# A change to a kernel

A Trainium2 kernel in Tile for eight cores. Each change is traced through the code before it is run; then its result is given, and at the end why.

## The inputs

From the reference program:

~~~python
kernel_name = 'mk_adj_resnorm_d1_adj_r2_b98219'
_drawn_inputs = setup_float32
def setup_float32(seed: int=0):
    np.random.seed(seed)
    _w = jnp.asarray
    def _rec_inputs():
        import jax
        import jax.numpy as jnp
        _gk = jax.random.key(0)
        x = -8.776e-05 + 1 * jax.random.normal(jax.random.fold_in(_gk, 1), (10000, 128), jnp.float32)
        _a = jax.random.bernoulli(jax.random.fold_in(_gk, 2), 0.0016, (10000, 10000))
        _a = jnp.logical_or(_a, jnp.eye(10000, dtype=bool))
        _af = _a.astype(jnp.float32)
        _af = _af * jax.random.uniform(jax.random.fold_in(_gk, 3), (10000, 10000), jnp.float32, 0.05, 1)
        adj = _af
        return (x, adj)
    x, adj = _rec_inputs()
    def _L0_gnn_setup():
        import jax, jax.numpy as jnp
        import numpy as np
        N_USER = 10000
        N_ITEM = 10000
        HID = 128
        key = jax.random.key(0)
        k1, k2, k3, k4, k5, k6, k7 = jax.random.split(key, 7)
        scale = 1.0 / np.sqrt(HID)
        return {'user_feat': jax.random.normal(k1, (N_USER, HID), dtype=jnp.float32), 'item_feat': jax.random.normal(k2, (N_ITEM, HID), dtype=jnp.float32), 'adj': jax.random.uniform(k3, (N_USER, N_ITEM), dtype=jnp.float32), 'W_item': jax.random.uniform(k4, (HID, HID), dtype=jnp.float32, minval=-scale, maxval=scale), 'b_item': jax.random.uniform(k5, (HID,), dtype=jnp.float32, minval=-scale, maxval=scale), 'W_user': jax.random.uniform(k6, (HID, HID), dtype=jnp.float32, minval=-scale, maxval=scale), 'b_user': jax.random.uniform(k7, (HID,), dtype=jnp.float32, minval=-scale, maxval=scale)}
    _L0_gnn_all = _L0_gnn_setup()
    _L0_gnn_in = {k: v for k, v in _L0_gnn_all.items() if k in ('item_feat', 'W_item', 'b_item', 'W_user', 'b_user')}
    del _L0_gnn_all
    return {'x': x, 'adj': adj, 'L0_gnn_item_feat': _L0_gnn_in['item_feat'], 'L0_gnn_W_item': _L0_gnn_in['W_item'], 'L0_gnn_b_item': _L0_gnn_in['b_item'], 'L0_gnn_W_user': _L0_gnn_in['W_user'], 'L0_gnn_b_user': _L0_gnn_in['b_user']}
def setup_float32(seed=0):
    import zlib
    import numpy as np
    out = dict(_drawn_inputs(seed))
    spreads = {}
    factors = {}
    for name, (base, spread) in spreads.items():
        noise = np.random.default_rng([zlib.crc32(name.encode()), seed]).standard_normal(out[name].shape)
        drawn = base * np.exp(spread * noise) if base else spread * noise
        out[name] = jnp.asarray(drawn.astype(out[name].dtype))
    for name, factor in factors.items():
        out[name] = (out[name] * factor).astype(out[name].dtype)
    return out
def setup_inputs():
    return {k: jnp.asarray(v).astype(jnp.bfloat16) for k, v in setup_float32(0).items()}
~~~

## The kernel

This version passes the check below.

~~~python
from concourse import bass, mybir
from concourse.masks import make_identity
from concourse.replica_groups import PhysicalAddress, get_dma_mask_from_physical, logical_to_physical_core_id
BF = mybir.dt.bfloat16
F32 = mybir.dt.float32
ALU = mybir.AluOpType
ACTF = mybir.ActivationFunctionType
N = 10000
D = 128
CORES = 8
ROWS = N // CORES
CH = 2496
CW = 2512
JB = 40
TAIL = CW - 64
JR = JB // CORES
PIECES = ((0, 20), (20, JB))
def input_shard_spec():
    ax = ("core_a", "core_b", "hbm")
    return {"adj": (ax, None), "x": (ax, None)}
def kernel(tc, ins, outs):
    nc = tc.nc
    out = outs[0]
    adj, x, item = ins["adj"], ins["x"], ins["L0_gnn_item_feat"]
    pid = nc.scalar.partition_id()
    units = [(256 * u, 128) for u in range(4)] + [(1024, 113)]
    with (
        tc.sbuf_pool(name="const", bufs=1) as cp,
        tc.sbuf_pool(name="abuf", bufs=6) as apool,
        tc.sbuf_pool(name="bbuf", bufs=6) as bpool,
        tc.sbuf_pool(name="small", bufs=3) as sp,
        tc.psum_pool(name="psacc", bufs=4) as pacc,
        tc.psum_pool(name="psT", bufs=2) as ptr,
        tc.psum_pool(name="psH", bufs=2) as phh,
    ):
        wi = cp.tile([128, D], BF, name="wi")
        nc.scalar.dma_start(out=wi[:], in_=ins["L0_gnn_W_item"][:, :])
        it = cp.tile([128, JR, 2, D], BF, name="it")
        base = (pid * (64 * JR)) - (pid // 7) * 64
        base = nc.s_assert_within(base, 0, CH - 64 * JR, skip_runtime_bounds_check_because="pid <= 7: 7 * 320 - 64 == 2176")
        for b in range(4):
            nc.scalar.dma_start(
                out=it[32 * b:32 * b + 32, :, :, :].rearrange("c k p f -> c k (p f)"),
                in_=item[bass.ds(base + CH * b, 64 * JR), :].rearrange("(k c p) f -> c k (p f)", k=JR, c=32),
            )
        wu = cp.tile([128, D], BF, name="wu")
        nc.scalar.dma_start(out=wu[:], in_=ins["L0_gnn_W_user"][:, :])
        bib = cp.tile([128, D], BF, name="bib")
        nc.scalar.dma_start(
            out=bib[:], in_=ins["L0_gnn_b_item"][:].rearrange("(o f) -> o f", o=1).to_broadcast([128, D])
        )
        itt = cp.tile([128, 2, D], BF, name="itt")
        nc.gpsimd.memset(itt[:], 0.0)
        nc.scalar.dma_start(
            out=itt[120:128, :, :].rearrange("c p f -> c (p f)"),
            in_=item[N - 16:N, :].rearrange("(c p) f -> c (p f)", p=2),
        )
        bi = cp.tile([1, D], BF, name="bi")
        nc.scalar.dma_start(out=bi[:], in_=ins["L0_gnn_b_item"][:].rearrange("(o f) -> o f", o=1))
        bu = cp.tile([1, D], BF, name="bu")
        nc.scalar.dma_start(out=bu[:], in_=ins["L0_gnn_b_user"][:].rearrange("(o f) -> o f", o=1))
        xs = []
        for u, (r0, m) in enumerate(units):
            t = cp.tile([128, 2, D], BF, name=f"x{u}")
            nc.scalar.dma_start(
                out=t[0:m, :, :].rearrange("m t f -> m (t f)"),
                in_=x[r0:r0 + 2 * m, :].rearrange("(m t) f -> m (t f)", t=2),
            )
            xs.append(t)
        ident = cp.tile([128, 128], BF, name="ident")
        make_identity(nc, ident[:])
        eps = cp.tile([128, 1], F32, name="eps")
        nc.gpsimd.memset(eps[:], 1e-5)
        ones = cp.tile([1, 128], BF, name="ones")
        nc.gpsimd.memset(ones[:], 1.0)
        tmask = cp.tile([1, 128], BF, name="tmask")
        nc.gpsimd.memset(tmask[:], 0.0)
        nc.gpsimd.memset(tmask[:, 120:128], 1.0)
        def transposed(dst, src, k):
            p = ptr.tile([128, 4, 128], BF, name="ptr")
            nc.tensor.transpose(p[:, 0, 0:k], src, ident[0:k, 0:k])
            nc.scalar.copy(dst, p[:, 0, 0:k])
        wiT = cp.tile([128, D], BF, name="wiT")
        transposed(wiT[:], wi[:], 128)
        mine = cp.tile([128, JR, 2, D], BF, name="mine")
        hall = cp.tile([128, CORES, JR, 2, D], BF, name="hall")
        itf, minef = it[:].rearrange("p k t f -> p (k t) f"), mine[:].rearrange("p k t f -> p (k t) f")
        for a, n in ((0, 4), (4, 4), (8, 2)):
            p = ptr.tile([128, 4, 128], BF, name="ptr")
            for i in range(n):
                nc.tensor.transpose(p[:, i, :], itf[:, a + i, :], ident[:])
            itT = sp.tile([128, 4, 128], BF, name="itT")
            nc.scalar.copy(itT[:, 0:n, :], p[:, 0:n, :])
            ph = phh.tile([128, 4, D], F32, name="ph")
            for i in range(n):
                nc.tensor.matmul(ph[:, i, :], lhsT=itT[:, i, :], rhs=wiT[:], start=True, stop=True)
            made = nc.vector.tensor_tensor(
                out=minef[:, a:a + n, :], in0=ph[:, 0:n, :], in1=bib[:, None, :].to_broadcast([128, n, D]), op=ALU.add
            )
        with tc.collective(replica_groups=[list(range(CORES))], shared_outs=[hall[:]], sems=1) as cc:
            (recv,) = cc.sems
            cc.remote_dma_broadcast_einops(
                hall[:].rearrange("p r k t f -> p r (k t f)"),
                mine[:].rearrange("p k t f -> p (k t f)"),
                remote_sem=recv, repeat="R p f -> S p R f",
            )
            cc.wait_inc(recv, 16, acquire=[hall[:]])
        ittT = cp.tile([128, 2, D], BF, name="ittT")
        ht = cp.tile([128, 2, D], BF, name="ht")
        p = ptr.tile([128, 4, 128], BF, name="ptr")
        for i in range(2):
            nc.tensor.transpose(p[:, i, :], itt[:, i, :], ident[:])
        nc.scalar.copy(ittT[:], p[:, 0:2, :])
        ph = phh.tile([128, 4, D], F32, name="ph")
        for i in range(2):
            nc.tensor.matmul(ph[:, i, :], lhsT=ittT[:, i, :], rhs=wiT[:], start=True, stop=False)
            nc.tensor.matmul(ph[:, i, :], lhsT=tmask[:], rhs=bi[:], start=False, stop=True)
        nc.scalar.copy(ht[:], ph[:, 0:2, :])
        wuT = cp.tile([128, D], BF, name="wuT")
        transposed(wuT[:], wu[:], 128)
        xT = []
        for u, (r0, m) in enumerate(units):
            for t in range(2):
                d = cp.tile([128, 128], BF, name=f"xT{u}_{t}")
                transposed(d[:, 0:m], xs[u][0:m, t, :], m)
                xT.append(d)
        send = [cp.tile([128, 2, D], BF, name=f"send{u}") for u in range(len(units))]
        gathered = [cp.tile([128, CORES - 1, 2, D], BF, name=f"gathered{u}") for u in range(len(units))]
        def weight(j, par):
            if j == JB - 1:
                return ht[:, par, :]
            r, k = (j // JR, j % JR) if j < 35 else (CORES - 1, j - 34)
            return hall[:, r, k, par, :]
        tiles = [(u, t) for u in range(len(units)) for t in range(2)]
        state = {}
        def load_and_transpose(n):
            u, t = tiles[n]
            r0, m = units[u]
            full = m // 32
            rest = m - 32 * full
            Bs = []
            for j0, j1 in PIECES:
                c0, c1 = 64 * j0, min(64 * j1, CW)
                A = apool.tile([128, 4, 1280], BF, name="A")
                if rest:
                    nc.gpsimd.memset(A[:, full, :], 0.0)
                for b in range(4):
                    src = adj[r0:r0 + 2 * m, CH * b + c0:CH * b + c1].rearrange("(m t) c -> t m c", t=2)[t]
                    d = nc.sync.dma_start(
                        out=A[32 * b:32 * b + 32, 0:full, 0:c1 - c0],
                        in_=src[0:32 * full, :].rearrange("(g i) c -> i g c", i=32),
                    )
                    if n == 1 and j0 == 0 and b == 0:
                        tc.add_manual_dep(
                            d.ins, made.ins.name,
                            mybir.DependencyInfo(mybir.DependencyClass.Sync, mybir.DependencyReason.DATA),
                            reason="all-gather first",
                        )
                    if rest:
                        nc.sync.dma_start(
                            out=A[32 * b:32 * b + rest, full, 0:c1 - c0], in_=src[32 * full:m, :]
                        )
                B = bpool.tile([128, 20, 128, 2], BF, name="B")
                A32 = A[:].bitcast(F32)
                B32 = B[:].bitcast(F32).rearrange("p j r o -> p j (r o)")
                jn = min(j1, JB - 1) - j0
                nc.vector.transpose(
                    out=B32[:, 0:jn, :].rearrange("p j (g i) -> p g j i", g=4),
                    in_=A32[:, :, 0:32 * jn].rearrange("p g (j c) -> p g j c", c=32),
                )
                if j1 == JB:
                    nc.vector.transpose(
                        out=B32[:, jn, :].rearrange("p (g i) -> p g i", g=4),
                        in_=A32[:, :, (TAIL - c0) // 2:(TAIL - c0) // 2 + 32],
                    )
                Bs.append(B)
            acc = pacc.tile([128, D], F32, name="acc")
            nc.tensor.matmul(acc[0:m, :], lhsT=xT[n][:, 0:m], rhs=wuT[:], start=True, stop=False)
            nc.tensor.matmul(acc[0:m, :], lhsT=ones[:, 0:m], rhs=bu[:], start=False, stop=False)
            for (j0, j1), B in zip(PIECES, Bs):
                for j in range(j0, j1):
                    for par in range(2):
                        nc.tensor.matmul(
                            acc[0:m, :], lhsT=B[:, j - j0, 0:m, par], rhs=weight(j, par),
                            start=False, stop=(j == JB - 1 and par == 1),
                        )
            state[n] = acc
        def finish(n):
            u, t = tiles[n]
            m = units[u][1]
            acc = state.pop(n)
            y = sp.tile([128, D], F32, name="y")
            nc.vector.scalar_tensor_tensor(
                out=y[0:m, :], in0=acc[0:m, :], scalar=0.0, in1=xs[u][0:m, t, :], op0=ALU.max, op1=ALU.add
            )
            st = sp.tile([128, 6], F32, name="st")
            nc.vector.bn_stats(out=st[0:m, :], in_=y[0:m, :])
            mv = sp.tile([128, 2], F32, name="mv")
            nc.vector.bn_aggr(out=mv[0:m, :], in_=st[0:m, :])
            sd = sp.tile([128, 1], F32, name="sd")
            nc.scalar.activation(sd[0:m, :], mv[0:m, 1:2], ACTF.Sqrt, bias=eps[0:m, :])
            rs = sp.tile([128, 1], F32, name="rs")
            nc.vector.reciprocal(rs[0:m, :], sd[0:m, :])
            nc.vector.tensor_scalar(
                out=send[u][0:m, t, :], in0=y[0:m, :], scalar1=mv[0:m, 0:1], scalar2=rs[0:m, :],
                op0=ALU.subtract, op1=ALU.mult,
            )
        with tc.manual_schedule(engines={mybir.EngineType.DVE}):
            done = 0
            for n in range(len(tiles)):
                load_and_transpose(n)
                lag = 2 if n < 6 else 1
                while done <= n - lag:
                    finish(done)
                    done += 1
            while done < len(tiles):
                finish(done)
                done += 1
        def store(engine, r, u, src):
            r0, m = units[u]
            engine.dma_start(
                out=out[r * ROWS + r0:r * ROWS + r0 + 2 * m, :].rearrange("(m t) f -> m (t f)", t=2),
                in_=src.rearrange("m t f -> m (t f)"),
            )
        with tc.collective(
            replica_groups=[list(range(CORES))], shared_outs=[g[:] for g in gathered], sems=len(units)
        ) as cc:
            for arm in tc.SwitchCoreId([mybir.EngineType.Pool], n=256):
                rank = arm.logical % CORES
                root = logical_to_physical_core_id(arm.logical - rank, arm.node_id_4)
                dst = PhysicalAddress.from_phys(root, node_id=arm.node_id_4)
                me = int(arm) % 128
                if rank == 0:
                    cc.wait_entry_barrier(synchronizes=[g[:] for g in gathered])
                for u, (r0, m) in enumerate(units):
                    if rank:
                        cc.remote_dma(
                            gathered[u][0:m, rank - 1, :, :].rearrange("m t f -> m (t f)"),
                            send[u][0:m, :, :].rearrange("m t f -> m (t f)"),
                            remote_sem=cc.sems[u], pid=dst.pnc, routing_id=dst.rid,
                            dma_engine_mask=get_dma_mask_from_physical(me, root),
                        )
                    else:
                        store(nc.gpsimd, 0, u, send[u][0:m, :, :])
                        total = 0
                        for r in range(1, CORES):
                            p = logical_to_physical_core_id(arm.logical + r, arm.node_id_4)
                            total += bin(get_dma_mask_from_physical(p, root)).count("1")
                        cc.wait_inc(cc.sems[u], total, acquire=[gathered[u][:]])
                        for r in range(1, CORES):
                            store(nc.gpsimd, r, u, gathered[u][0:m, r - 1, :, :])
~~~

## The check

Each version is built for the chip and then run in the instruction-level simulator with its race detector on. The run must end, and the outputs must be finite and agree with the reference within bounds. A version can fail by a data race, a semaphore race, a deadlock, NaN or inf, wrong values, a read of memory that it has not written, or a refusal by the build. The simulator fills memory that was never written with NaN and refuses most reads of bytes that still belong to an earlier tile. Tile gives a tile its slot at its first write; tiles of one tag take their slots in the order in which the code first writes them, while other ready work may be reordered; a deadlock over slots is found when the kernel is built.

## Change 1, to the kernel above

~~~diff
--- before.py
+++ after.py
@@ -8,7 +8,8 @@
 N = 10000
 D = 128
 CORES = 8
-ROWS = N // CORES
+ROWS = 1280
+ROWS0 = N - 7 * ROWS
 CH = 2496
 CW = 2512
 JB = 40
@@ -16,72 +17,66 @@
 JR = JB // CORES
 PIECES = ((0, 20), (20, JB))
 def input_shard_spec():
-    ax = ("core_a", "core_b", "hbm")
-    return {"adj": (ax, None), "x": (ax, None)}
+    return {}
 def kernel(tc, ins, outs):
     nc = tc.nc
     out = outs[0]
     adj, x, item = ins["adj"], ins["x"], ins["L0_gnn_item_feat"]
-    pid = nc.scalar.partition_id()
-    units = [(256 * u, 128) for u in range(4)] + [(1024, 113)]
+    pid = nc.sync.partition_id()
+    apid = nc.scalar.partition_id()
+    gpid = nc.gpsimd.partition_id()
+    def first_row(p):
+        r = p * ROWS - ((p + 7) // 8) * (ROWS - ROWS0)
+        return nc.s_assert_within(r, 0, N - ROWS, skip_runtime_bounds_check_because="p <= 7: 7 * 1280 - 240 == 8720")
+    row0, grow0 = first_row(pid), first_row(gpid)
+    units = [(256 * u, 128) for u in range(5)]
+    LAST0 = (ROWS0 - 1024) // 2
     with (
         tc.sbuf_pool(name="const", bufs=1) as cp,
-        tc.sbuf_pool(name="abuf", bufs=6) as apool,
         tc.sbuf_pool(name="bbuf", bufs=6) as bpool,
         tc.sbuf_pool(name="small", bufs=3) as sp,
         tc.psum_pool(name="psacc", bufs=4) as pacc,
         tc.psum_pool(name="psT", bufs=2) as ptr,
         tc.psum_pool(name="psH", bufs=2) as phh,
     ):
-        wi = cp.tile([128, D], BF, name="wi")
-        nc.scalar.dma_start(out=wi[:], in_=ins["L0_gnn_W_item"][:, :])
         it = cp.tile([128, JR, 2, D], BF, name="it")
-        base = (pid * (64 * JR)) - (pid // 7) * 64
+        base = (apid * (64 * JR)) - (apid // 7) * 64
         base = nc.s_assert_within(base, 0, CH - 64 * JR, skip_runtime_bounds_check_because="pid <= 7: 7 * 320 - 64 == 2176")
         for b in range(4):
             nc.scalar.dma_start(
                 out=it[32 * b:32 * b + 32, :, :, :].rearrange("c k p f -> c k (p f)"),
                 in_=item[bass.ds(base + CH * b, 64 * JR), :].rearrange("(k c p) f -> c k (p f)", k=JR, c=32),
             )
-        wu = cp.tile([128, D], BF, name="wu")
-        nc.scalar.dma_start(out=wu[:], in_=ins["L0_gnn_W_user"][:, :])
+        wi = cp.tile([128, D], BF, name="wi")
+        nc.gpsimd.dma_start(out=wi[:], in_=ins["L0_gnn_W_item"][:, :])
+        ident = cp.tile([128, 128], BF, name="ident")
+        make_identity(nc, ident[:])
         bib = cp.tile([128, D], BF, name="bib")
-        nc.scalar.dma_start(
+        nc.gpsimd.dma_start(
             out=bib[:], in_=ins["L0_gnn_b_item"][:].rearrange("(o f) -> o f", o=1).to_broadcast([128, D])
         )
         itt = cp.tile([128, 2, D], BF, name="itt")
-        nc.gpsimd.memset(itt[:], 0.0)
-        nc.scalar.dma_start(
-            out=itt[120:128, :, :].rearrange("c p f -> c (p f)"),
-            in_=item[N - 16:N, :].rearrange("(c p) f -> c (p f)", p=2),
-        )
+        nc.vector.memset(itt[:], 0.0)
+        eps = cp.tile([128, 1], F32, name="eps")
+        nc.vector.memset(eps[:], 1e-5)
+        ones = cp.tile([1, 128], BF, name="ones")
+        nc.vector.memset(ones[:], 1.0)
+        tmask = cp.tile([1, 128], BF, name="tmask")
+        nc.vector.memset(tmask[:], 0.0)
+        nc.vector.memset(tmask[:, 120:128], 1.0)
+        wu = cp.tile([128, D], BF, name="wu")
         bi = cp.tile([1, D], BF, name="bi")
-        nc.scalar.dma_start(out=bi[:], in_=ins["L0_gnn_b_item"][:].rearrange("(o f) -> o f", o=1))
         bu = cp.tile([1, D], BF, name="bu")
-        nc.scalar.dma_start(out=bu[:], in_=ins["L0_gnn_b_user"][:].rearrange("(o f) -> o f", o=1))
-        xs = []
-        for u, (r0, m) in enumerate(units):
-            t = cp.tile([128, 2, D], BF, name=f"x{u}")
-            nc.scalar.dma_start(
-                out=t[0:m, :, :].rearrange("m t f -> m (t f)"),
-                in_=x[r0:r0 + 2 * m, :].rearrange("(m t) f -> m (t f)", t=2),
-            )
-            xs.append(t)
-        ident = cp.tile([128, 128], BF, name="ident")
-        make_identity(nc, ident[:])
-        eps = cp.tile([128, 1], F32, name="eps")
-        nc.gpsimd.memset(eps[:], 1e-5)
-        ones = cp.tile([1, 128], BF, name="ones")
-        nc.gpsimd.memset(ones[:], 1.0)
-        tmask = cp.tile([1, 128], BF, name="tmask")
-        nc.gpsimd.memset(tmask[:], 0.0)
-        nc.gpsimd.memset(tmask[:, 120:128], 1.0)
+        xall = cp.tile([128, len(units), 2, D], BF, name="xall")
+        xs = [xall[:, u, :, :] for u in range(len(units))]
         def transposed(dst, src, k):
             p = ptr.tile([128, 4, 128], BF, name="ptr")
             nc.tensor.transpose(p[:, 0, 0:k], src, ident[0:k, 0:k])
             nc.scalar.copy(dst, p[:, 0, 0:k])
         wiT = cp.tile([128, D], BF, name="wiT")
-        transposed(wiT[:], wi[:], 128)
+        p = ptr.tile([128, 4, 128], BF, name="ptr")
+        nc.tensor.transpose(p[:, 0, :], wi[:], ident[:])
+        nc.vector.tensor_copy(wiT[:], p[:, 0, :])
         mine = cp.tile([128, JR, 2, D], BF, name="mine")
         hall = cp.tile([128, CORES, JR, 2, D], BF, name="hall")
         itf, minef = it[:].rearrange("p k t f -> p (k t) f"), mine[:].rearrange("p k t f -> p (k t) f")
@@ -90,7 +85,7 @@
             for i in range(n):
                 nc.tensor.transpose(p[:, i, :], itf[:, a + i, :], ident[:])
             itT = sp.tile([128, 4, 128], BF, name="itT")
-            nc.scalar.copy(itT[:, 0:n, :], p[:, 0:n, :])
+            nc.vector.tensor_copy(itT[:, 0:n, :], p[:, 0:n, :])
             ph = phh.tile([128, 4, D], F32, name="ph")
             for i in range(n):
                 nc.tensor.matmul(ph[:, i, :], lhsT=itT[:, i, :], rhs=wiT[:], start=True, stop=True)
@@ -99,12 +94,34 @@
             )
         with tc.collective(replica_groups=[list(range(CORES))], shared_outs=[hall[:]], sems=1) as cc:
             (recv,) = cc.sems
-            cc.remote_dma_broadcast_einops(
-                hall[:].rearrange("p r k t f -> p r (k t f)"),
-                mine[:].rearrange("p k t f -> p (k t f)"),
-                remote_sem=recv, repeat="R p f -> S p R f",
-            )
-            cc.wait_inc(recv, 16, acquire=[hall[:]])
+            for arm in tc.SwitchCoreId([mybir.EngineType.Pool], n=256):
+                rank, me = arm.logical % CORES, int(arm) % 128
+                phys = [logical_to_physical_core_id(arm.logical - rank + r, arm.node_id_4) for r in range(CORES)]
+                by_mask = {}
+                for q in phys:
+                    by_mask.setdefault(get_dma_mask_from_physical(me, q), []).append(q)
+                total = 0
+                for mask, targets in sorted(by_mask.items()):
+                    dsts = []
+                    for q in targets:
+                        a = PhysicalAddress.from_phys(q, node_id=arm.node_id_4)
+                        dsts.append(bass.Dst(hall[:, rank, :, :, :].rearrange("p k t f -> p (k t f)"), rid=a.rid, pnc=a.pnc, write_sem=recv.sem))
+                        total += bin(mask).count("1")
+                    cc.remote_dma_fused([
+                        bass.RemoteDMATransfer(dma_engine_mask=mask, srcs=[mine[:].rearrange("p k t f -> p (k t f)")], dsts=dsts)
+                    ])
+                cc.wait_inc(recv, total, acquire=[hall[:]])
+        nc.gpsimd.dma_start(out=wu[:], in_=ins["L0_gnn_W_user"][:, :])
+        nc.gpsimd.dma_start(
+            out=itt[120:128, :, :].rearrange("c p f -> c (p f)"),
+            in_=item[N - 16:N, :].rearrange("(c p) f -> c (p f)", p=2),
+        )
+        nc.gpsimd.dma_start(out=bi[:], in_=ins["L0_gnn_b_item"][:].rearrange("(o f) -> o f", o=1))
+        nc.gpsimd.dma_start(out=bu[:], in_=ins["L0_gnn_b_user"][:].rearrange("(o f) -> o f", o=1))
+        nc.gpsimd.dma_start(
+            out=xall[:].rearrange("m u t f -> m u (t f)"),
+            in_=x[bass.ds(grow0, ROWS), :].rearrange("(u m t) f -> m u (t f)", m=128, t=2),
+        )
         ittT = cp.tile([128, 2, D], BF, name="ittT")
         ht = cp.tile([128, 2, D], BF, name="ht")
         p = ptr.tile([128, 4, 128], BF, name="ptr")
@@ -133,46 +150,56 @@
             return hall[:, r, k, par, :]
         tiles = [(u, t) for u in range(len(units)) for t in range(2)]
         state = {}
-        def load_and_transpose(n):
+        abufs = [cp.tile([128, 4, 1280], BF, name=f"A{i}") for i in range(6)]
+        def load(dst, u, t, c0, c1, n=128):
+            ds = []
+            for b in range(4):
+                src = adj[bass.ds(row0 + units[u][0], 256), CH * b + c0:CH * b + c1].rearrange("(m t) c -> t m c", t=2)[t]
+                if n == 128:
+                    o, src = dst[32 * b:32 * b + 32, :, :], src.rearrange("(g i) c -> i g c", i=32)
+                else:
+                    o, src = dst[32 * b:32 * b + n, 0, :], src[0:n, :]
+                ds.append(nc.sync.dma_start(out=o, in_=src))
+            return ds
+        def load_and_transpose(n, between):
             u, t = tiles[n]
-            r0, m = units[u]
-            full = m // 32
-            rest = m - 32 * full
+            m = 128
             Bs = []
-            for j0, j1 in PIECES:
-                c0, c1 = 64 * j0, min(64 * j1, CW)
-                A = apool.tile([128, 4, 1280], BF, name="A")
-                if rest:
-                    nc.gpsimd.memset(A[:, full, :], 0.0)
-                for b in range(4):
-                    src = adj[r0:r0 + 2 * m, CH * b + c0:CH * b + c1].rearrange("(m t) c -> t m c", t=2)[t]
-                    d = nc.sync.dma_start(
-                        out=A[32 * b:32 * b + 32, 0:full, 0:c1 - c0],
-                        in_=src[0:32 * full, :].rearrange("(g i) c -> i g c", i=32),
-                    )
-                    if n == 1 and j0 == 0 and b == 0:
-                        tc.add_manual_dep(
-                            d.ins, made.ins.name,
-                            mybir.DependencyInfo(mybir.DependencyClass.Sync, mybir.DependencyReason.DATA),
-                            reason="all-gather first",
-                        )
-                    if rest:
-                        nc.sync.dma_start(
-                            out=A[32 * b:32 * b + rest, full, 0:c1 - c0], in_=src[32 * full:m, :]
-                        )
+            for pi, (j0, j1) in enumerate(PIECES):
+                A = abufs[(2 * n + pi) % len(abufs)]
                 B = bpool.tile([128, 20, 128, 2], BF, name="B")
                 A32 = A[:].bitcast(F32)
                 B32 = B[:].bitcast(F32).rearrange("p j r o -> p j (r o)")
-                jn = min(j1, JB - 1) - j0
-                nc.vector.transpose(
-                    out=B32[:, 0:jn, :].rearrange("p j (g i) -> p g j i", g=4),
-                    in_=A32[:, :, 0:32 * jn].rearrange("p g (j c) -> p g j c", c=32),
-                )
-                if j1 == JB:
+                cuts = [(j0, j1)] if n < 8 else [(j0, j0 + 10), (j0 + 10, j1)]
+                for a, e in cuts:
+                    c0, c1 = 64 * a, min(64 * e, CW)
+                    dst = A[:, :, c0 - 64 * j0:c1 - 64 * j0]
+                    if u < len(units) - 1:
+                        ds = load(dst, u, t, c0, c1)
+                        if n == 1 and j0 == 0:
+                            tc.add_manual_dep(
+                                ds[0].ins, made.ins.name,
+                                mybir.DependencyInfo(mybir.DependencyClass.Sync, mybir.DependencyReason.DATA),
+                                reason="all-gather first",
+                            )
+                    else:
+                        with tc.If(pid == 0) as cmp:
+                            load(dst, u, t, c0, c1, LAST0)
+                        with cmp.Else():
+                            load(dst, u, t, c0, c1)
+                for a, e in cuts:
+                    q0, q1 = a - j0, min(e, JB - 1) - j0
                     nc.vector.transpose(
-                        out=B32[:, jn, :].rearrange("p (g i) -> p g i", g=4),
-                        in_=A32[:, :, (TAIL - c0) // 2:(TAIL - c0) // 2 + 32],
+                        out=B32[:, q0:q1, :].rearrange("p j (g i) -> p g j i", g=4),
+                        in_=A32[:, :, 32 * q0:32 * q1].rearrange("p g (j c) -> p g j c", c=32),
                     )
+                    if e == JB:
+                        o = (TAIL - 64 * j0) // 2
+                        nc.vector.transpose(
+                            out=B32[:, q1, :].rearrange("p (g i) -> p g i", g=4), in_=A32[:, :, o:o + 32]
+                        )
+                if pi == 0:
+                    between()
                 Bs.append(B)
             acc = pacc.tile([128, D], F32, name="acc")
             nc.tensor.matmul(acc[0:m, :], lhsT=xT[n][:, 0:m], rhs=wuT[:], start=True, stop=False)
@@ -207,21 +234,15 @@
             )
         with tc.manual_schedule(engines={mybir.EngineType.DVE}):
             done = 0
-            for n in range(len(tiles)):
-                load_and_transpose(n)
-                lag = 2 if n < 6 else 1
-                while done <= n - lag:
+            def finish_upto(k):
+                nonlocal done
+                while done <= k:
                     finish(done)
                     done += 1
-            while done < len(tiles):
-                finish(done)
-                done += 1
-        def store(engine, r, u, src):
-            r0, m = units[u]
-            engine.dma_start(
-                out=out[r * ROWS + r0:r * ROWS + r0 + 2 * m, :].rearrange("(m t) f -> m (t f)", t=2),
-                in_=src.rearrange("m t f -> m (t f)"),
-            )
+            for n in range(len(tiles)):
+                load_and_transpose(n, lambda: finish_upto(n - 1 if n >= 7 else -1))
+                finish_upto(n - 2)
+            finish_upto(len(tiles) - 1)
         with tc.collective(
             replica_groups=[list(range(CORES))], shared_outs=[g[:] for g in gathered], sems=len(units)
         ) as cc:
@@ -241,11 +262,18 @@
                             dma_engine_mask=get_dma_mask_from_physical(me, root),
                         )
                     else:
-                        store(nc.gpsimd, 0, u, send[u][0:m, :, :])
+                        k = m if u < len(units) - 1 else LAST0
+                        nc.gpsimd.dma_start(
+                            out=out[r0:r0 + 2 * k, :].rearrange("(m t) f -> m (t f)", t=2),
+                            in_=send[u][0:k, :, :].rearrange("m t f -> m (t f)"),
+                        )
                         total = 0
                         for r in range(1, CORES):
                             p = logical_to_physical_core_id(arm.logical + r, arm.node_id_4)
                             total += bin(get_dma_mask_from_physical(p, root)).count("1")
                         cc.wait_inc(cc.sems[u], total, acquire=[gathered[u][:]])
-                        for r in range(1, CORES):
-                            store(nc.gpsimd, r, u, gathered[u][0:m, r - 1, :, :])
+                        nc.gpsimd.dma_start(
+                            out=out[ROWS0:, :].rearrange("(r q) f -> r q f", q=ROWS)[:, r0:r0 + 2 * m, :]
+                            .rearrange("r (m t) f -> m r (t f)", t=2),
+                            in_=gathered[u][:].rearrange("m r t f -> m r (t f)"),
+                        )
~~~

### Trace

1. The diff, in order.
 - `ROWS` becomes 1280 and `ROWS0 = N - 7*ROWS` = 1040. `input_shard_spec` returns `{}`.
 - Partition ids are read on sync, scalar and gpsimd. `first_row` gives `row0` and `grow0`. There are five units of 128, and `LAST0` = 8.
 - Pool `abuf` is dropped. The `wi`/`bib` loads move to gpsimd and small memsets to VectorE. `x{u}` becomes `xall`.
 - The `wiT` and `itT` copies out of PSUM move to VectorE.
 - The broadcast becomes `remote_dma_fused` per core arm, waiting for a computed `total`. The `wu`, `itt`, `bi`, `bu` and `xall` loads follow it on gpsimd.
 - `abufs` are six const tiles. Loads use `row0`, unit 4 sits in `tc.If`/`Else`, and pieces of n >= 8 are cut in two.
 - `finish` is moved through `between`. Output stores have new row ranges.

2. Are the row ranges exact? For p = 0, (0+7)//8 = 0, so the row is 0. For p = 1, 1280 - 240 = 1040. For p = 4, 5120 - 240 = 4880. For p = 7, 8960 - 240 = 8720, and 8720 + 1280 = 10000. The assertion's bound N - ROWS is 8720. The largest adjacency window starts at 8720 + 1024 = 9744 and ends at 10000. Core 0 owns 0 to 1040, and its `xall` reads rows 0 to 1280, which exist in the unsharded x. The ranges partition N.

3. Space: six A tiles of 4*1280*2 = 10240 bytes replace six pool slots of the same size, and `xall` is 5*512 bytes, as the five old tiles were. There is no growth to add.

4. Early setup. `itt[:]` is set on VectorE before the gpsimd DMA into partitions 120:128, a tracked overlap of one tile. `tensor_copy` reads bf16 from PSUM into SBUF; the Trainium skill's PSUM page allows VectorE PSUM reads of any dtype at element alignment. `ident`, `wi`, `it` and `bib` are each written before their readers under the same names. `wu`, `bi`, `bu` and `xall` are allocated early, but every consumer comes after their DMAs in code. These close.

5. Does the gpsimd wait create a cycle? `mine` depends on `it` (scalar DMA), `wi`, `bib`, PE transposes and VectorE copies, none of which needs a load behind `cc.wait_inc`. The PE work that does, from `ittT` onward, is written after the `mine` matmuls. VectorE may transpose A tiles until its six B slots fill; B of n = 3 needs the matmuls of n = 0, which need `hall`, whose sender needs only earlier VectorE work. The dependency `made.ins.name` holds n = 1 loads behind `made`, and `made` needs no A tile. No cycle is found.

6. Semaphore count. Each arm sends its `mine` into slot `rank` of all eight cores, itself included: `hall[:, rank, ...]` at the destination. `by_mask` groups the eight targets, and every target lands in exactly one transfer, so each core's eight slots are written once. `total` adds `bin(mask).count("1")` per target, over mask(me, q). What arrives is the sum over senders of mask(q, me). Do these agree? The old wait was 16 for eight sources. The mask function's body is not printed, so equality rests on the popcount being symmetric between pairs; the printed lines show no disagreement. `recv` has one wait on each core and is used nowhere else. Left open as a residual risk.

7. Entry into the first collective: must a receiver be ready? `hall` has no earlier local writer or reader, and the wait acquires `hall[:]`. The explicit `wait_entry_barrier` in the second collective is only on rank 0, which sends nothing; senders there call `remote_dma` without one. `remote_dma_fused` is likewise called on all ranks, each of which sends. No printed line gives a fault.

8. A tiles. Index (2n+pi)%6: n = 0 uses 0, 1; n = 4 uses 2, 3; n = 8 uses 4, 5; n = 9 uses 0, 1. The parity follows pi, so even tiles always hold 1280 columns and odd ones 2512 - 1280 = 1232. On core 0 the last unit writes only partitions 32b to 32b+8 of group 0. Is anything read unwritten? Tiles 4 and 5 were filled by n = 2 and 5, tiles 0 and 1 by n = 0, 3 and 6, all four groups over these columns. The rest is old finite data of the same tile, not another tile's.

9. Does the stale data reach an output? Group 0, i in 0..7 transposes into B rows 0..7, which are output rows 0..7 of `acc`; the remaining rows hold finite nonsense. Rank 0 stores `send[u][0:8]` for u = 4, rows 1024 to 1040. Rows of a matmul output do not mix and layer norm is per partition, so the nonsense stays out.

10. Cuts for n = 8. (0,10) and (10,20) load columns 0:640 and 640:1280, and transpose `q` 0:10 and 10:20. (20,30) loads 1280:1920 into 0:640. (30,40) loads 1920:2512 into 640:1232; q0 = 10, q1 = 19, reading 320:608 in fp32 units. The tail reads o = (2448-1280)/2 = 584 to 616, or 1232 bf16 columns, into B index 19. For n = 0 the second piece has q 0:19 and the same tail. All 40 entries of B are written.

11. `tc.If(pid == 0)` tests a sync value and holds only sync DMAs, four in each arm. Its writes overlap the A slice of earlier transposes and of the following ones, so the tile history gives both orders. Both transposes come after the loads of both cuts in code. How waits are balanced across arms is not printed; the language describes Tile generating all semaphores.

12. `finish` order. At n = 7 `between` runs `finish_upto(6)` after piece 0's transposes; `state[6]` exists. At n = 9 it finishes 8, and the end finishes 9. The matmuls of n-1 need only B tiles already transposed. In code order, live `acc` tiles stay at three or fewer, of four slots. For n = 2, `finish(0)` follows its transposes. Each n is finished once.

13. Stores. `out[1040:]` has 8960 rows, viewed as 7 by 1280; [:, r0:r0+256] maps to m r (t f), matching `gathered[u]` as m r (t f), r = rank - 1. Rank 1 lands at 1040, rank 7 at 8720. Rank 0's rows up to 1040 do not overlap these. The store follows `wait_inc(cc.sems[u], total, ...)`.

14. Weighing. Geometry, coverage, stale rows and ordering all close. Two things rest on unprinted behaviour: mask popcount symmetry (step 6) and the branch handling (step 11). Neither is shown faulty. The riskiest new access is core 0's short load into a reused A tile, closed by the full loads of n = 2, 5, 3 and 6 and by the `send[u][0:k, :, :]` store. The forecast is a pass, with a hang from the count as the next likeliest outcome.

Verdict before the run: it passes the check (chance of passing: 70 in 100).

### Result

The version passed the check.

## Why change 1 passed

A near version read memory that it had not written, or went out of bounds:

~~~text
concourse.bass_interp.WorkerFailure: Worker process crashed during simulation: 1 (exit code 1)
Worker 1 raised RuntimeError: Attempt to read data for sbuf tensor A_1895 (id: 114) accessed memory that's potentially conflicting with
- A_1557 (line 169, id: 82)
~~~

From that version to this one:

~~~diff
--- before.py
+++ after.py
@@ -34,5 +34,4 @@
     with (
         tc.sbuf_pool(name="const", bufs=1) as cp,
-        tc.sbuf_pool(name="abuf", bufs=6) as apool,
         tc.sbuf_pool(name="bbuf", bufs=6) as bpool,
         tc.sbuf_pool(name="small", bufs=3) as sp,
@@ -152,4 +151,5 @@
         tiles = [(u, t) for u in range(len(units)) for t in range(2)]
         state = {}
+        abufs = [cp.tile([128, 4, 1280], BF, name=f"A{i}") for i in range(6)]
         def load(dst, u, t, c0, c1, n=128):
             ds = []
@@ -167,5 +167,5 @@
             Bs = []
             for pi, (j0, j1) in enumerate(PIECES):
-                A = apool.tile([128, 4, 1280], BF, name="A")
+                A = abufs[(2 * n + pi) % len(abufs)]
                 B = bpool.tile([128, 20, 128, 2], BF, name="B")
                 A32 = A[:].bitcast(F32)
~~~

The easiest place to break is core 0's last unit. There `load(dst, u, t, c0, c1, LAST0)` writes 8 partitions per block of 32, in group 0 only, yet `nc.vector.transpose` reads all 128 partitions and four groups of `A`.

With `A = apool.tile(...)` the slot belonged to a new tile whose other bytes were still an earlier tile's. The simulator refuses that read: `A_1895` conflicts with `A_1557`. The message does not print the pair's trips; likely a tile of n = 8 over one that used the same slot. How worker 1 maps to a core is not printed.

`A = abufs[(2 * n + pi) % len(abufs)]` makes both one tile. Over the columns that the transposes read, tiles 4 and 5 are filled at n = 2 and 5, tiles 0 and 1 at n = 0, 3 and 6, so n = 8 and 9 read finite bytes of the same tile. The deciding rule comes from the check and the message.

The stale values stay in rows that rank 0 does not store: `send[u][0:k, :, :]` with k = 8. The parent's memset of group `full` was no longer needed. The check is a simulator run, so it does not show what a chip does.

The trace in hindsight. The forecast was right. Step 8 decided it: the short load, the slot index and the full earlier loads; step 9 closed the values.

Step 5 has two false statements. It asks "Does the gpsimd wait create a cycle?" and speaks of "a load behind `cc.wait_inc`": the call only announces a count and holds no engine; later readers of `hall[:]` wait. It also says that the dependency "holds n = 1 loads behind `made`"; the printed edge is on `ds[0]` of the first piece alone. Its absence of a cycle stands.

Step 1 leaves out the removed memset of `A[:, full, :]`, which step 8 needed to set aside.

Steps 6 and 11 rested on unprinted mask and branch behaviour; step 7 left open that the senders call no explicit `wait_entry_barrier`. The pass settles the three for this simulator run only.

To carry over. When a partial load feeds a full-tile read, check whether the unwritten bytes belong to the same tile, already written in full, or to a fresh pool tile in a reused slot; then check that the stale rows are never stored.
